# A change to a kernel

A Trainium2 kernel in raw Bass. Each change is traced through the code before it is run; then its result is given, and at the end why.

## The inputs

From the reference program:

~~~python
kernel_name = 'mk_flamingo_gated_d2_seqx_r8_4f32b3'
~~~

The reference program's inputs, by name, type and shape:

~~~text
x: float32 [16, 256, 128]
ctx_512: float32 [16, 1601, 64]
g_xattn: float32 [2]
g_ffn: float32 [2]
L0_xattn_Wk: float32 [128, 128]
L0_xattn_bk: float32 [128]
L0_xattn_Wq: float32 [128, 128]
L0_xattn_bq: float32 [128]
L0_xattn_Wv: float32 [128, 128]
L0_xattn_bv: float32 [128]
L0_xattn_Wck: float32 [64, 128]
L0_xattn_bck: float32 [128]
L0_xattn_Wcq: float32 [128, 128]
L0_xattn_bcq: float32 [128]
L0_xattn_Wcv: float32 [64, 128]
L0_xattn_bcv: float32 [128]
L0_xattn_Wp: float32 [128, 128]
L0_xattn_bp: float32 [128]
L0_ffn_norm1_w: float32 [128]
L0_ffn_w1: float32 [512, 128]
L0_ffn_act_scale: float32 [1]
L0_ffn_act_bias: float32 [1]
L0_ffn_norm2_w: float32 [512]
L0_ffn_w2: float32 [128, 512]
L1_xattn_Wq: float32 [128, 128]
L1_xattn_bq: float32 [128]
L1_xattn_Wk: float32 [64, 128]
L1_xattn_bk: float32 [128]
L1_xattn_Wv: float32 [64, 128]
L1_xattn_bv: float32 [128]
L1_xattn_Wo: float32 [128, 128]
L1_xattn_bo: float32 [128]
L1_ffn_router_w: float32 [8, 128]
L1_ffn_gate_w: float32 [8, 128, 256]
L1_ffn_gate_b: float32 [8, 256]
L1_ffn_up_w: float32 [8, 128, 256]
L1_ffn_up_b: float32 [8, 256]
L1_ffn_down_w: float32 [8, 256, 128]
L1_ffn_down_b: float32 [8, 128]
~~~

## The kernel

This version passes the check below. Parts that the changes do not touch are left out, as marked.

~~~python
from contextlib import ExitStack
import numpy as np
import concourse.bass as bass
from concourse import mybir
F32 = mybir.dt.float32
BF16 = mybir.dt.bfloat16
ALU = mybir.AluOpType
ACT = mybir.ActivationFunctionType
AX_X = mybir.AxisListType.X
P = 128
NB = 16
T = 256
QT = T // P
C = 128
H = 16
D = C // H
NK = 1601
# ... lines 18 to 23 left out
NE = 8
FF = 256
FT = FF // P
QUADS = 4
HQ = H // QUADS
PARTS = 3
TERMS = PARTS * PARTS * D
ROWS = TERMS + PARTS
# ... lines 32 to 35 left out
EPS_LN, EPS_NORM, EPS_Q = 1e-5, 1e-8, 1e-5
CHUNK = 512
CHUNKS = [(c * CHUNK, min(CHUNK, NK - c * CHUNK)) for c in range(4)]
# ... lines 39 to 44 stand in the diff
        self.tiles = KT if cross else QT
        self.maxima = HQ * QT * (4 if cross else 1)
        self.tile0, self.mx0, self.cross_number = tile0, mx0, cross_number
def plan():
    jobs, tile, mx, xn = [[], []], 0, 0, 0
    for layer in range(2):
        for quad in range(QUADS):
            for cross in ((True, False) if layer == 0 else (True,)):
                j = Job(cross, layer, quad, sum(map(len, jobs)), tile, mx, xn)
                jobs[layer].append(j)
                tile, mx, xn = tile + j.tiles, mx + j.maxima, xn + cross
    return jobs, tile, mx, xn
JOBS, TILES, MAXIMA, CROSSES = plan()
NJ = sum(map(len, JOBS))
assert TILES % P_RING == 0 and TILES % ST_RING == 0 and MAXIMA % MX_RING == 0 and NJ % 2 == 0
def share(job, slots, slot):
    return range(job.maxima * slot // slots, job.maxima * (slot + 1) // slots)
def misc_order():
    out = []
    def context(layer):
        for what in ("ctxT", "key", "val"):
            out.extend(f"{what}{layer}.{c}" for c in range(4))
    def attention(layer):
        jobs = JOBS[layer]
        out.append(f"nT{jobs[0].number}")
        for n, job in enumerate(jobs):
            for slot in range(job.tiles):
                if slot == 1 and n:
                    out.append(f"Y{jobs[n - 1].number}")
                if slot == min(4, job.tiles - 1) and n + 1 < len(jobs):
                    out.append(f"nT{jobs[n + 1].number}")
        out.append(f"Y{jobs[-1].number}")
        out.extend([f"yT{layer}", f"proj{layer}"])
    context(0)
    out.extend(["xT0", "qc0", "q0", "k0", "v0"])
    attention(0)
    out.extend(["a1T", "hid.0", "hid.1", "a2T.0", "a2T.1", "ffn"])
    context(1)
    out.extend(["xT1", "qc1"])
    attention(1)
    out.extend(["xT2", "router", "prT"])
    for e in range(NE):
        out.extend([f"gate{e}", f"up{e}", f"down{e}"])
    out.append("downb")
    return {name: n for n, name in enumerate(out)}
MISC = misc_order()
NM = len(MISC)
# ... lines 92 to 107 left out
def flamingo_gated_blocks(nc, w, x_d, ctx_d, out_d):
# ... lines 109 to 112 left out
    with ExitStack() as stack:
# ... lines 114 to 139 left out
        wide_b = sb("wide_b", [P, 2, HID])
# ... lines 141 to 151 left out
        gate = sb("gate", [P, NE, FF])
        up = sb("up", [P, NE, FF])
        down = sb("down", [P, NE * FT, C])
# ... lines 155 to 162 left out
        kpart = [sb(f"kpart{i}", [P, NK], BF16) for i in range(PARTS)]
# ... lines 164 to 171 left out
        qpart = sb("qpart", [P, 3, PARTS, T], BF16)
# ... lines 173 to 182 left out
        probs = sb("probs", [P, P_RING, HQ * T])
# ... lines 184 to 187 left out
        npart = sb("npart", [P, 2, QT, PARTS, HQ], BF16)
        nT = sb("nT", [PARTS * HQ, 2, T], BF16)
# ... lines 190 to 214 left out
        ST = [stack.enter_context(nc.psum_tensor(f"ST{i}", [P, 2 * CHUNK], F32)) for i in range(ST_RING)]
        MX = [stack.enter_context(nc.psum_tensor(f"MX{i}", [P, CHUNK], F32)) for i in range(MX_RING)]
# ... lines 217 to 223 left out
        misc_full = sem("misc_full")
        misc_free = sem("misc_free")
        ctx_in, x_in, stored = sem("ctx_in"), sem("x_in"), sem("stored")
        kparts_ready = sem("kparts_ready")
        kx_in = [sem(f"kx_in{g}") for g in range(QUADS)]
        q_in = [sem(f"q_in{i}") for i in range(4)]
        qparts_ready = sem("qparts_ready")
        quad_scored = sem("quad_scored")
        self_scored = sem("self_scored")
        mean_ready, rstd_ready, xn_ready = sem("mean_ready"), sem("rstd_ready"), sem("xn_ready")
        mx_full, mx_free = sem("mx_full"), sem("mx_free")
        nm_ready, nparts_ready = sem("nm_ready"), sem("nparts_ready")
        max_in = [sem(f"max_in{i}") for i in range(2)]
        st_full, exp_done, masked, probs_free = sem("st_full"), sem("exp_done"), sem("masked"), sem("probs_free")
        yt_ready, y_ready = sem("yt_ready"), sem("y_ready")
        xb_ready = sem("xb_ready")
# ... lines 240 to 250 stand in the diff
        def use(b, name):
            return NM * b + MISC[name] + 1
        loads = [
# ... lines 254 to 270 left out
            (gate[:, :, :], w["L1_ffn_gate_w"].rearrange("e d f -> d e f")),
            (up[:, :, :], w["L1_ffn_up_w"].rearrange("e d f -> d e f")),
            (down[:, :, :], w["L1_ffn_down_w"].rearrange("e (t p) d -> p (e t) d", p=P)),
# ... lines 274 to 277 left out
        LOADED = 16 * len(loads)
        POOL_SET, DVE_SET, ACT_SET, PE_SET = 9, 6, 4, 2
# ... lines 280 to 305 stand in the diff
                        for r in range(PARTS):
# ... lines 307 to 324 stand in the diff
                    for i in range(PARTS):
# ... lines 326 to 347 stand in the diff
                send_queries(b, 0, QX[0], False)
                send_queries(b, 1, QS, False)
                send_queries(b, 2, KS, True)
                for job in JOBS[0]:
                    send_maximum(b, job)
                load_context(b, 1)
                send_keys(b, 1)
# ... lines 355 to 364 stand in the diff
            g = nc.gpsimd
            link(g.memset(ident[:, :], 0.0))
# ... lines 367 to 386 left out
            pool.wait_ge(pool_set, POOL_SET)
            pool.wait_ge(loaded, LOADED)
# ... lines 389 to 400 stand in the diff
                g.tensor_tensor(rms[:, site, :], rms[:, site, :], minus_half[:, 0:QT], ALU.pow).then_inc(rms_ready, 1)
# ... lines 402 to 428 stand in the diff
                link(g.tensor_copy(npart[:, k, :, 1, :], nres[:, k, :, :]))
                g.tensor_tensor(npart[:, k, :, 2, :], nres[:, k, :, :], npart[:, k, :, 1, :],
# ... lines 431 to 437 stand in the diff
                    v = v.rearrange("p (j q) -> p j q", j=HQ)[:, :, 0:P]
                else:
                    v = v[:, 0:HQ * P].rearrange("p (j q) -> p j q", j=HQ)
                g.affine_select(out=v, in_=v, pattern=[[0, HQ], [1, P]], compare_op=ALU.is_ge, fill=0.0, base=0,
                                channel_multiplier=-1).then_inc(masked, 1)
            def attention(b, layer):
                jobs = JOBS[layer]
                split_maximum(b, jobs[0])
                split_maximum(b, jobs[1])
                for n, job in enumerate(jobs):
                    if not job.cross:
                        for t in range(job.tiles):
                            mask_probs(b, job, t)
                    if n + 2 < len(jobs):
# ... lines 452 to 461 stand in the diff
                g.tensor_tensor(xb[:, layer, :, :], src[:, :, :], bb, ALU.add).then_inc(xb_ready, 1)
            with pool.Fori(0, NB) as b:
# ... lines 464 to 467 left out
                for which in range(3):
                    split_queries(b, which)
# ... lines 470 to 476 stand in the diff
                rsqrt_rms(b, 1)
                split_keys(b, 1)
# ... lines 479 to 485 left out
        def _(act):
            a = nc.scalar
            link = Link(act, act_step, ACT_STEPS)
            act.sem_inc(exp_done, ST_RING)
# ... lines 490 to 503 left out
            link(a.mul(down[:, :, :], down[:, :, :], tf_half[:, 0:1]))
            a.mul(down_b[:, :], down_b[:, :], tf[0:NE, 1:2]).then_inc(act_set, 1)
# ... lines 506 to 522 stand in the diff
                    filled(b, f"val{layer}.{c}")
                    t0, rows = 4 * c, (P if c < 3 else TAIL)
                    t1 = min(t0 + 4, KT)
                    a.copy(VX[layer][0:rows, t0:t1, :, 0:D],
                           MS[0:rows, 0:(t1 - t0) * C].rearrange("p (t h d) -> p t h d", h=H, d=D)).then_inc(misc_free, 1)
            def turned(b, name, dst, src):
                filled(b, name)
# ... lines 530 to 549 stand in the diff
                turn_maximum(b, jobs[0])
                for n, job in enumerate(jobs):
                    for t in range(job.tiles):
# ... lines 553 to 560 stand in the diff
                            take_values(b, jobs[n - 1])
                        if t == min(4, job.tiles - 1) and n + 1 < len(jobs):
                            turn_maximum(b, jobs[n + 1])
                take_values(b, jobs[-1])
            with act.Fori(0, NB) as b:
# ... lines 566 to 568 left out
                queries(b, 0, "qc0", 0)
                queries(b, 1, "q0", 1)
# ... lines 571 to 584 stand in the diff
                for t in range(QT):
                    turned(b, f"a2T.{t}", a2T[:, t, :, :], MSB[:, 0:HID].rearrange("p (k q) -> p k q", k=HT))
                context(b, 1)
                turned(b, "xT1", xnT[:, 1, :], MS[:, 0:T])
                queries(b, 3, "qc1", 3)
# ... lines 590 to 596 stand in the diff
                    filled(b, f"gate{e}")
                    for t in range(FT):
# ... lines 599 to 601 left out
                    last.then_inc(misc_free, 1)
                link.end_turn()
        @block.vector
        def _(dve):
            v = nc.vector
            link = Link(dve, dve_step, DVE_STEPS)
            dve.sem_inc(mx_free, MX_RING)
# ... lines 609 to 627 left out
            def layer_norm(b, site, src):
                for t in range(QT):
                    s = v.bn_stats(stats[:, site, t, :], src[:, t, :])
                link(s)
                stand_alone(dve)
# ... lines 633 to 646 stand in the diff
                else:
                    t = n % QT
                    keys = (t + 1) * P
                    stand_alone(dve)
                    ins = v.tensor_tensor_reduce(out=mxs[:, 0:keys], in0=bank[:, 0:keys], in1=causal[:, 2 * P - keys:2 * P],
                                                 scale=1.0, scalar=LOWEST, op0=ALU.add, op1=ALU.max,
# ... lines 653 to 663 stand in the diff
                                    negate=True).then_inc(nm_ready, 1)
                else:
# ... lines 666 to 672 stand in the diff
                v.tensor_tensor(dst[:, :, job.quad * HQ:(job.quad + 1) * HQ, :], y[:, :, :, 0:D],
                                rden[:, :, :].unsqueeze(3).broadcast_to([P, QT, HQ, D]), ALU.mult).then_inc(misc_free, 1)
            def attention(b, layer):
                jobs = JOBS[layer]
                for job in jobs[0:2]:
                    for n in range(job.maxima):
                        maximum(b, job, n)
                    negate_maximum(b, job)
                for n, job in enumerate(jobs):
                    for t in range(job.tiles):
                        if n + 2 < len(jobs):
                            for m in share(jobs[n + 2], job.tiles, t):
                                maximum(b, jobs[n + 2], m)
                        if t == 1 and n:
                            divide(b, jobs[n - 1])
                    if n + 2 < len(jobs):
# ... lines 689 to 699 stand in the diff
                link(v.reciprocal(qs[:, site, :], amax[:, site, :]))
                link(v.tensor_scalar(qs[:, site, :], qs[:, site, :], 127.0, None, ALU.mult))
                back = wstat[:, 0:1] if site == 0 else ma2t[:, 0:1]
                v.tensor_scalar(dq[:, site, :], amax[:, site, :], 1.0 / 127.0, back, ALU.mult, ALU.mult)
                for t in range(QT):
                    s = v.tensor_scalar(xh[:, t, :], xh[:, t, :], qs[:, site, t:t + 1], MAGIC, ALU.mult, ALU.add)
# ... lines 706 to 719 stand in the diff
                src = pr
                for n in range(2):
# ... lines 722 to 731 left out
                link(v.tensor_tensor(pr[:, :, :], pr[:, :, :], hot[:, 0, :, :], ALU.mult))
                link(v.tensor_reduce(r1[:, 1, :], pr[:, :, :], AX_X, ALU.add))
# ... lines 734 to 799 stand in the diff
        @block.tensor
        def _(pe):
            t_ = nc.tensor
            pe.sem_inc(probs_free, P_RING)
            pe.sem_inc(quad_scored, QUADS)
# ... lines 805 to 815 left out
            t_.transpose(ST[1][:, CHUNK:CHUNK + 2 * NE * FT], bias_rows[:, :],
                         ident[0:2 * NE * FT, 0:2 * NE * FT]).then_inc(pe_set, 1)
# ... lines 818 to 826 stand in the diff
                    for t in range(4 * c, min(4 * c + 4, KT)):
                        n = P if t < FULL else TAIL
                        last = t_.transpose(MS[0:CC, (t % 4) * P:(t % 4) * P + n], ctx[0:n, t * CC:(t + 1) * CC], ident[0:n, 0:n])
                    last.then_inc(misc_full, 1)
                for c, (at, n) in enumerate(CHUNKS):
                    open_misc(b, f"key{layer}.{c}")
                    t_.matmul(MS[:, 0:n], wck[layer][:, :], ctxT[:, at:at + n], start=True, stop=True).then_inc(misc_full, 1)
                for c in range(len(CHUNKS)):
# ... lines 835 to 839 left out
                    last.then_inc(misc_full, 1)
            def turn_tokens(b, name, src):
                for t in range(QT):
                    last = t_.transpose(MS[:, t * P:(t + 1) * P], src[:, t, :], ident[:, :])
                last.then_inc(misc_full, 1)
            def by_channel(b, name, weight, site):
                open_misc(b, name)
                t_.matmul(MS[:, 0:T], weight[:, :], xnT[:, site, :], start=True, stop=True).then_inc(misc_full, 1)
            def maximum(b, job, n):
# ... lines 849 to 860 stand in the diff
                    rhs = KX[0:TERMS, h, at:at + keys]
                else:
                    j, t = n // QT, n % QT
                    h, keys, q = job.quad * HQ + j, (t + 1) * P, QS
                    rhs = KS[0:TERMS, h, 0:keys]
# ... lines 866 to 872 stand in the diff
                                        npart[:, job.number % 2, t, :, :].rearrange("p r h -> p (r h)"), ident_b[:, :])
                last.then_inc(misc_full, 1)
# ... lines 875 to 882 stand in the diff
                        n, lo, q, keys = (P if t < FULL else TAIL), 0, QX[job.layer], KX
                    else:
                        n, lo, q, keys = P, t * P, QS, KS
                    last = t_.matmul(ST[k % ST_RING][0:n, j * (T - lo):(j + 1) * (T - lo)], keys[:, h, t * P:t * P + n],
                                     q[:, h, lo:T], start=True, stop=True)
                last.then_inc(st_full, 1)
# ... lines 889 to 899 stand in the diff
                for j in range(HQ):
                    h = job.quad * HQ + j
                    last = t_.matmul(PV[32 * j:32 * j + D + 1, lo:T], vals[0:n, t, h, :],
                                     probs[0:n, k % P_RING, j * (T - lo):(j + 1) * (T - lo)],
                                     start=(t == 0), stop=(t == job.tiles - 1))
                    if t == job.tiles - 1 and j == 0:
                        last.then_inc(quad_scored if job.cross else self_scored, 1)
# ... lines 907 to 913 stand in the diff
            def attention(b, layer):
                jobs = JOBS[layer]
                for job in jobs[0:2]:
                    for n in range(job.maxima):
                        maximum(b, job, n)
                turn_maximum(b, jobs[0])
                before = None
                for n, job in enumerate(jobs):
                    for t in range(job.tiles):
                        score(b, job, t)
                        if before is not None:
                            values(b, *before)
                        before = (job, t)
                        if n + 2 < len(jobs):
                            for m in share(jobs[n + 2], job.tiles, t):
# ... lines 929 to 931 left out
                        if t == min(4, job.tiles - 1) and n + 1 < len(jobs):
                            turn_maximum(b, jobs[n + 1])
                values(b, *before)
# ... lines 935 to 941 stand in the diff
                    last = t_.matmul(MS[:, t * C:(t + 1) * C], yT[:, t * P:(t + 1) * P], (wo1 if layer else wp0)[:, :],
                                     start=True, stop=True)
                last.then_inc(misc_full, 1)
# ... lines 945 to 951 stand in the diff
                by_channel(b, "k0", wk0, 0)
                open_misc(b, "v0")
                for t in range(QT):
                    last = t_.matmul(MS[:, t * C:(t + 1) * C], xnT[:, 0, t * P:(t + 1) * P], wv0[:, :], start=True, stop=True)
# ... lines 956 to 962 stand in the diff
                for t in range(QT):
                    open_misc(b, f"hid.{t}")
# ... lines 965 to 971 stand in the diff
                open_misc(b, "ffn")
                for t in range(QT):
                    for k in range(HT):
                        last = t_.matmul(MS[:, t * C:(t + 1) * C], a2T[:, t, k, :], t2T[:, k, :], start=(k == 0),
                                         stop=(k == HT - 1))
# ... lines 977 to 988 stand in the diff
                    last = t_.matmul(MS[:, t * NE:(t + 1) * NE], xnT[:, 2, t * P:(t + 1) * P], rwT[:, :], start=True, stop=True)
                last.then_inc(misc_full, 1)
# ... lines 991 to 993 left out
                last.then_inc(misc_full, 1)
                for e in range(NE):
                    for name, weight in (("gate", gate), ("up", up)):
# ... lines 997 to 1000 left out
                        last.then_inc(misc_full, 1)
                    open_misc(b, f"down{e}")
                    for t in range(QT):
                        for f in range(FT):
                            last = t_.matmul(MS[:, t * C:(t + 1) * C], hh[:, f, t * P:(t + 1) * P],
                                             down[:, e * FT + f, :], start=(f == 0), stop=(f == FT - 1))
                    last.then_inc(misc_full, 1)
                open_misc(b, "downb")
                for t in range(QT):
                    last = t_.matmul(MS[:, t * C:(t + 1) * C], prT[:, t * P:(t + 1) * P], down_b[:, :], start=True, stop=True)
                last.then_inc(misc_full, 1)
# ... lines 1012 to 1034 left out
~~~

## The check

Each version is built for the chip and then run in the instruction-level simulator with its race detector on. The run must end, and the outputs must be finite and agree with the reference within bounds. A version can fail by a data race, a semaphore race, a deadlock, NaN or inf, wrong values, a read of memory that it has not written, or a refusal by the build. The simulator fills memory that was never written with NaN and refuses most reads of bytes that still belong to an earlier tile.

## Change 1, to the kernel above

~~~diff
--- before.py
+++ after.py
@@ -39,6 +39,7 @@
 MXW = [401, 401, 401, 398]
 MX0 = [0, 401, 802, 1203]
 P_RING, ST_RING, MX_RING = 2, 2, 2
+BASE = 1
 class Job:
     def __init__(self, cross, layer, quad, number, tile0, mx0, cross_number):
         self.cross, self.layer, self.quad, self.number = cross, layer, quad, number
@@ -240,11 +241,16 @@
         ssq_ready, rms_ready = sem("ssq_ready"), sem("rms_ready")
         a1_ready, a2_ready, sq_ready, h2_ready = sem("a1_ready"), sem("a2_ready"), sem("sq_ready"), sem("h2_ready")
         lg_ready, e_ready, wts_ready = sem("lg_ready"), sem("e_ready"), sem("wts_ready")
+        counted = [misc_full, misc_free, ctx_in, x_in, stored, kparts_ready, *kx_in, *q_in, qparts_ready, quad_scored,
+                   self_scored, mean_ready, rstd_ready, xn_ready, mx_full, mx_free, nm_ready, nparts_ready, *max_in,
+                   st_full, exp_done, masked, probs_free, yt_ready, y_ready, xb_ready, ssq_ready, rms_ready, a1_ready,
+                   a2_ready, sq_ready, h2_ready, lg_ready, e_ready, wts_ready]
         key_rows = nc.dram_tensor("key_rows", [2, PARTS, P, NK], BF16, kind="Internal").ap()
         query_rows = nc.dram_tensor("query_rows", [4, PARTS, P, T], BF16, kind="Internal").ap()
         max_rows = nc.dram_tensor("max_rows", [2, PARTS * HQ, T], BF16, kind="Internal").ap()
         key_out, max_out = sem("key_out"), [sem(f"max_out{i}") for i in range(2)]
         q_out = [sem(f"q_out{i}") for i in range(4)]
+        counted += [key_out, *max_out, *q_out]
         block = stack.enter_context(nc.Block())
         def stand_alone(eng):
             eng.sem_inc(passed, 1)
@@ -280,26 +286,28 @@
         SENT = 16 * PARTS * PARTS
         @block.sync
         def _(sp):
+            for s in counted:
+                sp.sem_inc(s, BASE)
             for dst, src in loads:
                 sp.dma_start(dst, src).then_inc(loaded, 16)
             sp.wait_ge(pool_set, POOL_SET)
             def load_context(b, layer):
-                sp.wait_ge(misc_full, use(b, "ctxT0.3") if layer else NM * b)
+                sp.wait_ge(misc_full, (use(b, "ctxT0.3") if layer else NM * b) + BASE)
                 stand_alone(sp)
                 sp.dma_start(ctx[:, 0:FULL * CC], ctx_main[b]).then_inc(ctx_in, 16)
                 sp.dma_start(ctx[0:TAIL, FULL * CC:KT * CC], ctx_tail[b]).then_inc(ctx_in, 16)
             def send_keys(b, layer):
-                sp.wait_ge(kparts_ready, len(CHUNKS) * (2 * b + layer + 1))
+                sp.wait_ge(kparts_ready, len(CHUNKS) * (2 * b + layer + 1) + BASE)
                 stand_alone(sp)
                 for g in range(QUADS):
-                    sp.wait_ge(kx_in[g], SENT * (2 * b + layer))
+                    sp.wait_ge(kx_in[g], SENT * (2 * b + layer) + BASE)
                     stand_alone(sp)
                 for i in range(PARTS):
                     sp.dma_start(key_rows[layer, i], kpart[i][:, :]).then_inc(key_out, 16)
-                sp.wait_ge(key_out, 16 * PARTS * (2 * b + layer + 1))
+                sp.wait_ge(key_out, 16 * PARTS * (2 * b + layer + 1) + BASE)
                 stand_alone(sp)
                 for g in range(QUADS):
-                    sp.wait_ge(quad_scored, CROSSES * b + layer * QUADS + g + 1)
+                    sp.wait_ge(quad_scored, CROSSES * b + layer * QUADS + g + 1 + BASE)
                     stand_alone(sp)
                     for i in range(PARTS):
                         src = key_rows[layer, i, g * HQ * D:(g + 1) * HQ * D, :].rearrange("(h d) n -> d h n", d=D)
@@ -307,18 +315,18 @@
                             row = (i * PARTS + r) * D
                             sp.dma_start(KX[row:row + D, g * HQ:(g + 1) * HQ, :], src).then_inc(kx_in[g], 16)
             def send_queries(b, which, dst, key_side):
-                sp.wait_ge(qparts_ready, 4 * b + which + 1)
-                stand_alone(sp)
-                sp.wait_ge(q_in[which], SENT * b)
+                sp.wait_ge(qparts_ready, 4 * b + which + 1 + BASE)
+                stand_alone(sp)
+                sp.wait_ge(q_in[which], SENT * b + BASE)
                 stand_alone(sp)
                 sp.dma_start(query_rows[which].rearrange("r p n -> p r n"), qpart[:, which % 3, :, :]).then_inc(q_out[which], 16)
-                sp.wait_ge(q_out[which], 16 * b + 16)
+                sp.wait_ge(q_out[which], 16 * b + 16 + BASE)
                 stand_alone(sp)
                 if which in (1, 2):
-                    sp.wait_ge(self_scored, QUADS * b)
+                    sp.wait_ge(self_scored, QUADS * b + BASE)
                     stand_alone(sp)
                 else:
-                    sp.wait_ge(quad_scored, CROSSES * b + (QUADS if which == 3 else 0))
+                    sp.wait_ge(quad_scored, (CROSSES * b + (QUADS if which == 3 else 0)) + BASE)
                     stand_alone(sp)
                 for j in range(PARTS):
                     src = query_rows[which, j].rearrange("(h d) n -> d h n", d=D)
@@ -326,22 +334,22 @@
                         row = ((j * PARTS + i) if key_side else (i * PARTS + j)) * D
                         sp.dma_start(dst[row:row + D, :, :], src).then_inc(q_in[which], 16)
             def send_maximum(b, job):
-                sp.wait_ge(misc_free, use(b, f"nT{job.number}"))
+                sp.wait_ge(misc_free, use(b, f"nT{job.number}") + BASE)
                 stand_alone(sp)
                 k, before = job.number % 2, NJ // 2 * b + job.number // 2
                 q = QX[job.layer] if job.cross else QS
-                sp.wait_ge(max_in[k], 16 * before)
+                sp.wait_ge(max_in[k], 16 * before + BASE)
                 stand_alone(sp)
                 sp.dma_start(max_rows[k], nT[:, k, :]).then_inc(max_out[k], 16)
-                sp.wait_ge(max_out[k], 16 * before + 16)
+                sp.wait_ge(max_out[k], 16 * before + 16 + BASE)
                 stand_alone(sp)
                 sp.dma_start(q[TERMS:ROWS, job.quad * HQ:(job.quad + 1) * HQ, :],
                              max_rows[k].rearrange("(r h) n -> r h n", h=HQ)).then_inc(max_in[k], 16)
             with sp.Fori(0, NB) as b:
                 load_context(b, 0)
-                sp.wait_ge(xb_ready, 2 * b)
-                stand_alone(sp)
-                sp.wait_ge(xn_ready, 4 * b)
+                sp.wait_ge(xb_ready, 2 * b + BASE)
+                stand_alone(sp)
+                sp.wait_ge(xn_ready, 4 * b + BASE)
                 stand_alone(sp)
                 sp.dma_start(x0[:, :, :], x_v[b]).then_inc(x_in, 16)
                 send_keys(b, 0)
@@ -355,10 +363,10 @@
                 send_queries(b, 3, QX[1], False)
                 for job in JOBS[1]:
                     send_maximum(b, job)
-                sp.wait_ge(misc_free, use(b, "downb"))
+                sp.wait_ge(misc_free, use(b, "downb") + BASE)
                 stand_alone(sp)
                 sp.dma_start(out_v[b], acc[:, :, :]).then_inc(stored, 16)
-            sp.wait_ge(stored, 16 * NB)
+            sp.wait_ge(stored, 16 * NB + BASE)
         @block.gpsimd
         def _(pool):
             link = Link(pool, pool_step, POOL_STEPS, lambda: stand_alone(pool))
@@ -389,12 +397,12 @@
             pool.wait_ge(act_set, ACT_SET)
             pool.wait_ge(dve_set, DVE_SET)
             def rsqrt_norm(b, site):
-                pool.wait_ge(mean_ready, 4 * b + site + 1)
+                pool.wait_ge(mean_ready, 4 * b + site + 1 + BASE)
                 stand_alone(pool)
                 link(g.tensor_scalar(rstd[:, site, :], mv[:, site, :, 1], EPS_LN, 1.0, ALU.add, ALU.mult))
                 g.tensor_tensor(rstd[:, site, :], rstd[:, site, :], minus_half[:, 0:QT], ALU.pow).then_inc(rstd_ready, 1)
             def rsqrt_rms(b, site):
-                pool.wait_ge(ssq_ready, 2 * b + site + 1)
+                pool.wait_ge(ssq_ready, 2 * b + site + 1 + BASE)
                 stand_alone(pool)
                 link(g.tensor_scalar(rms[:, site, :], ssq[:, site, :], 1.0 / (HID if site else C), EPS_NORM,
                                      ALU.mult, ALU.add))
@@ -402,27 +410,27 @@
             def split_keys(b, layer):
                 for c, (at, n) in enumerate(CHUNKS):
                     s = slice(at, at + n)
-                    pool.wait_ge(misc_free, use(b, f"key{layer}.{c}"))
+                    pool.wait_ge(misc_free, use(b, f"key{layer}.{c}") + BASE)
                     stand_alone(pool)
                     link(g.tensor_tensor(kres[:, 0:n], kf[:, 0:n], kpart[0][:, s], ALU.subtract))
                     link(g.tensor_copy(kpart[1][:, s], kres[:, 0:n]))
                     g.tensor_tensor(kpart[2][:, s], kres[:, 0:n], kpart[1][:, s], ALU.subtract).then_inc(kparts_ready, 1)
-                    pool.wait_ge(kparts_ready, len(CHUNKS) * (2 * b + layer) + c + 1)
+                    pool.wait_ge(kparts_ready, len(CHUNKS) * (2 * b + layer) + c + 1 + BASE)
                     stand_alone(pool)
             def split_queries(b, which):
-                pool.wait_ge(misc_free, use(b, ("qc0", "q0", "k0", "qc1")[which]))
+                pool.wait_ge(misc_free, use(b, ("qc0", "q0", "k0", "qc1")[which]) + BASE)
                 stand_alone(pool)
                 w = which % 3
                 link(g.tensor_tensor(qres[:, :], qf[:, which % 2, :], qpart[:, w, 0, :], ALU.subtract))
                 link(g.tensor_copy(qpart[:, w, 1, :], qres[:, :]))
                 g.tensor_tensor(qpart[:, w, 2, :], qres[:, :], qpart[:, w, 1, :], ALU.subtract).then_inc(qparts_ready, 1)
-                pool.wait_ge(qparts_ready, 4 * b + which + 1)
+                pool.wait_ge(qparts_ready, 4 * b + which + 1 + BASE)
                 stand_alone(pool)
             def split_maximum(b, job):
                 k = job.number % 2
-                pool.wait_ge(nm_ready, NJ * b + job.number + 1)
+                pool.wait_ge(nm_ready, NJ * b + job.number + 1 + BASE)
                 stand_alone(pool)
-                pool.wait_ge(misc_full, use(b, f"nT{job.number - 2}") if job.number >= 2 else NM * b)
+                pool.wait_ge(misc_full, (use(b, f"nT{job.number - 2}") if job.number >= 2 else NM * b) + BASE)
                 stand_alone(pool)
                 link(g.tensor_copy(npart[:, k, :, 0, :], nm[:, k, :, :]))
                 link(g.tensor_tensor(nres[:, k, :, :], nm[:, k, :, :], npart[:, k, :, 0, :], ALU.subtract))
@@ -431,7 +439,7 @@
                                 ALU.subtract).then_inc(nparts_ready, 1)
             def mask_probs(b, job, t):
                 k = job.tile0 + t
-                pool.wait_ge(exp_done, TILES * b + k + 1 + ST_RING)
+                pool.wait_ge(exp_done, TILES * b + k + 1 + ST_RING + BASE)
                 stand_alone(pool)
                 v = probs[:, k % P_RING, :]
                 if t == 0:
@@ -452,10 +460,10 @@
                         split_maximum(b, jobs[n + 2])
             def residual_bias(b, layer):
                 if layer == 0:
-                    pool.wait_ge(x_in, 16 * b + 16)
+                    pool.wait_ge(x_in, 16 * b + 16 + BASE)
                     stand_alone(pool)
                 else:
-                    pool.wait_ge(misc_free, use(b, "ffn"))
+                    pool.wait_ge(misc_free, use(b, "ffn") + BASE)
                     stand_alone(pool)
                 src = x2 if layer else x0
                 bb = bp[layer][:, :].unsqueeze(1).broadcast_to([P, QT, C])
@@ -470,7 +478,7 @@
                 attention(b, 0)
                 rsqrt_norm(b, 1)
                 rsqrt_rms(b, 0)
-                pool.wait_ge(sq_ready, b + 1)
+                pool.wait_ge(sq_ready, b + 1 + BASE)
                 stand_alone(pool)
                 g.tensor_scalar(h2[:, :, :], h2[:, :, :], act_s[:, 0:1], act_b[:, 0:1], ALU.mult,
                                 ALU.add).then_inc(h2_ready, 1)
@@ -506,17 +514,17 @@
             a.mul(ma2t[:, :], wstat[:, 1:2], tf[:, 0:1]).then_inc(act_set, 1)
             act.wait_ge(act_set, ACT_SET)
             def filled(b, name):
-                act.wait_ge(misc_full, use(b, name))
+                act.wait_ge(misc_full, use(b, name) + BASE)
             def context(b, layer):
                 for c, (at, n) in enumerate(CHUNKS):
                     filled(b, f"ctxT{layer}.{c}")
                     a.copy(ctxT[0:CC, at:at + n], MS[0:CC, 0:n]).then_inc(misc_free, 1)
                 for c, (at, n) in enumerate(CHUNKS):
                     filled(b, f"key{layer}.{c}")
-                    act.wait_ge(kparts_ready, len(CHUNKS) * (2 * b + layer) + c)
+                    act.wait_ge(kparts_ready, len(CHUNKS) * (2 * b + layer) + c + BASE)
                     if c == 0:
                         for g in range(QUADS):
-                            act.wait_ge(kx_in[g], SENT * (2 * b + layer))
+                            act.wait_ge(kx_in[g], SENT * (2 * b + layer) + BASE)
                     a.copy(kf[:, 0:n], MS[:, 0:n])
                     a.copy(kpart[0][:, at:at + n], MS[:, 0:n]).then_inc(misc_free, 1)
                 for c in range(len(CHUNKS)):
@@ -530,20 +538,20 @@
                 a.copy(dst, src).then_inc(misc_free, 1)
             def queries(b, which, name, bias):
                 filled(b, name)
-                act.wait_ge(qparts_ready, 4 * b + max(which - 1, 0))
-                act.wait_ge(q_in[which], SENT * b)
+                act.wait_ge(qparts_ready, 4 * b + max(which - 1, 0) + BASE)
+                act.wait_ge(q_in[which], SENT * b + BASE)
                 if which in (0, 3):
-                    act.wait_ge(q_in[3 - which], SENT * (b + (which == 3)))
+                    act.wait_ge(q_in[3 - which], SENT * (b + (which == 3)) + BASE)
                 v = bias_col[:, bias:bias + 1]
                 a.activation(qf[:, which % 2, :], MS[:, 0:T], ACT.Identity, bias=v)
                 a.activation(qpart[:, which % 3, 0, :], MS[:, 0:T], ACT.Identity, bias=v).then_inc(misc_free, 1)
             def turn_maximum(b, job):
                 filled(b, f"nT{job.number}")
-                act.wait_ge(max_in[job.number % 2], 16 * (NJ // 2 * b + job.number // 2))
+                act.wait_ge(max_in[job.number % 2], 16 * (NJ // 2 * b + job.number // 2) + BASE)
                 a.copy(nT[:, job.number % 2, :], MSB[0:PARTS * HQ, 0:T]).then_inc(misc_free, 1)
             def take_values(b, job):
-                act.wait_ge(probs_free, TILES * b + job.tile0 + job.tiles + P_RING)
-                act.wait_ge(misc_full, use(b, f"Y{job.number - 2}") if job.number >= 2 else NM * b)
+                act.wait_ge(probs_free, TILES * b + job.tile0 + job.tiles + P_RING + BASE)
+                act.wait_ge(misc_full, (use(b, f"Y{job.number - 2}") if job.number >= 2 else NM * b) + BASE)
                 a.copy(yt[:, job.number % 2, :], PV[:, 0:T]).then_inc(yt_ready, 1)
             def attention(b, layer):
                 jobs = JOBS[layer]
@@ -553,8 +561,8 @@
                         k = job.tile0 + t
                         rows = TAIL if job.cross and t == FULL else P
                         cols = HQ * T if job.cross or t == 0 else HQ * P
-                        act.wait_ge(st_full, TILES * b + k + 1)
-                        act.wait_ge(probs_free, TILES * b + k + 1)
+                        act.wait_ge(st_full, TILES * b + k + 1 + BASE)
+                        act.wait_ge(probs_free, TILES * b + k + 1 + BASE)
                         a.activation(probs[0:rows, k % P_RING, 0:cols], ST[k % ST_RING][0:rows, 0:cols],
                                      ACT.Exp).then_inc(exp_done, 1)
                         if t == 0 and n:
@@ -571,14 +579,14 @@
                 queries(b, 2, "k0", 2)
                 attention(b, 0)
                 turned(b, "yT0", yT[:, :], MS[:, 0:T])
-                act.wait_ge(xn_ready, 4 * b + 2)
+                act.wait_ge(xn_ready, 4 * b + 2 + BASE)
                 for t in range(QT):
                     sq = a.activation(h2[:, t, 0:C], xn[:, 1, t, :], ACT.Square, accum_out=ssq[:, 0, t:t + 1])
                 sq.then_inc(ssq_ready, 1)
                 turned(b, "a1T", a1T[:, :], MSB[:, 0:T])
-                act.wait_ge(misc_free, use(b, "hid.1"))
+                act.wait_ge(misc_free, use(b, "hid.1") + BASE)
                 a.activation(h2[:, :, :], hr[:, :, :], ACT.Square).then_inc(sq_ready, 1)
-                act.wait_ge(h2_ready, b + 1)
+                act.wait_ge(h2_ready, b + 1 + BASE)
                 for t in range(QT):
                     sq = a.activation(hr[:, t, :], h2[:, t, :], ACT.Square, accum_out=ssq[:, 1, t:t + 1])
                 sq.then_inc(ssq_ready, 1)
@@ -590,7 +598,7 @@
                 attention(b, 1)
                 turned(b, "yT1", yT[:, :], MS[:, 0:T])
                 turned(b, "xT2", xnT[:, 2, :], MS[:, 0:T])
-                act.wait_ge(lg_ready, b + 1)
+                act.wait_ge(lg_ready, b + 1 + BASE)
                 a.activation(lg[:, :, :], lg[:, :, :], ACT.Exp).then_inc(e_ready, 1)
                 turned(b, "prT", prT, MS[0:NE, 0:T])
                 for e in range(NE):
@@ -633,14 +641,14 @@
                 for t in range(QT):
                     s = v.bn_aggr(mv[:, site, t, :], stats[:, site, t, :])
                 s.then_inc(mean_ready, 1)
-                dve.wait_ge(rstd_ready, 4 * b + site + 1)
+                dve.wait_ge(rstd_ready, 4 * b + site + 1 + BASE)
                 for t in range(QT):
                     s = v.tensor_scalar(xn[:, site % 2, t, :], src[:, t, :], mv[:, site, t, 0:1], rstd[:, site, t:t + 1],
                                         ALU.subtract, ALU.mult)
                 s.then_inc(xn_ready, 1)
             def maximum(b, job, n):
                 k = job.mx0 + n
-                dve.wait_ge(mx_full, MAXIMA * b + k + 1)
+                dve.wait_ge(mx_full, MAXIMA * b + k + 1 + BASE)
                 bank = MX[k % MX_RING]
                 if job.cross:
                     ins = v.reduce_max(mx[:, job.number % 2, n:n + 1], bank[:, 0:MXW[n % 4]], AX_X)
@@ -653,11 +661,11 @@
                                                  accum_out=mx[:, job.number % 2, n:n + 1])
                 ins.then_inc(mx_free, 1)
                 if not job.cross:
-                    dve.wait_ge(mx_free, MAXIMA * b + k + 1 + MX_RING)
+                    dve.wait_ge(mx_free, MAXIMA * b + k + 1 + MX_RING + BASE)
             def negate_maximum(b, job):
                 k = job.number % 2
-                dve.wait_ge(mx_free, MAXIMA * b + job.mx0 + job.maxima + MX_RING)
-                dve.wait_ge(nparts_ready, NJ * b + max(job.number - 1, 0))
+                dve.wait_ge(mx_free, MAXIMA * b + job.mx0 + job.maxima + MX_RING + BASE)
+                dve.wait_ge(nparts_ready, NJ * b + max(job.number - 1, 0) + BASE)
                 out = nm[:, k, :, :].rearrange("p t h -> p h t")
                 if job.cross:
                     v.tensor_reduce(out, mx[:, k, :].rearrange("p (h t c) -> p h t c", h=HQ, t=QT), AX_X, ALU.max,
@@ -666,7 +674,7 @@
                     v.tensor_scalar(out, mx[:, k, 0:HQ * QT].rearrange("p (h t) -> p h t", t=QT), -1.0, None,
                                     ALU.mult).then_inc(nm_ready, 1)
             def divide(b, job):
-                dve.wait_ge(misc_full, use(b, f"Y{job.number}"))
+                dve.wait_ge(misc_full, use(b, f"Y{job.number}") + BASE)
                 y = MS[:, 0:QT * P].rearrange("p (t j r) -> p t j r", t=QT, j=HQ)
                 link(v.reciprocal(rden[:, :, :], y[:, :, :, D]))
                 dst = yx[job.layer] if job.cross else ys
@@ -689,11 +697,11 @@
                         negate_maximum(b, jobs[n + 2])
                 divide(b, jobs[-1])
             def project(b, layer, dst):
-                dve.wait_ge(misc_full, use(b, f"proj{layer}"))
-                dve.wait_ge(xb_ready, 2 * b + layer + 1)
+                dve.wait_ge(misc_full, use(b, f"proj{layer}") + BASE)
+                dve.wait_ge(xb_ready, 2 * b + layer + 1 + BASE)
                 v.tensor_tensor(dst[:, :, :], MS[:, 0:T].rearrange("p (t c) -> p t c", t=QT), xb[:, layer, :, :],
                                 ALU.add).then_inc(misc_free, 1)
-                dve.wait_ge(misc_free, use(b, f"proj{layer}"))
+                dve.wait_ge(misc_free, use(b, f"proj{layer}") + BASE)
             def quantise(b, site, xh, q, ready):
                 link(v.tensor_reduce(amax[:, site, :], xh, AX_X, ALU.max, apply_absolute_value=True))
                 link(v.tensor_scalar(amax[:, site, :], amax[:, site, :], EPS_Q, None, ALU.max))
@@ -706,14 +714,14 @@
                 link(s)
                 v.tensor_scalar(q, xh, MAGIC, None, ALU.subtract).then_inc(ready, 1)
             def route(b):
-                dve.wait_ge(misc_full, use(b, "router"))
+                dve.wait_ge(misc_full, use(b, "router") + BASE)
                 L = MS[:, 0:QT * NE].rearrange("p (t e) -> p t e", t=QT)
                 def wide(ap):
                     return ap.unsqueeze(2).broadcast_to([P, QT, NE])
                 index = index_score[:, :].unsqueeze(1).broadcast_to([P, QT, NE])
                 link(v.tensor_reduce(r1[:, 0, :], L, AX_X, ALU.max))
                 v.tensor_tensor(lg[:, :, :], L, wide(r1[:, 0, :]), ALU.subtract).then_inc(lg_ready, 1)
-                dve.wait_ge(e_ready, b + 1)
+                dve.wait_ge(e_ready, b + 1 + BASE)
                 link(v.tensor_reduce(r1[:, 1, :], lg[:, :, :], AX_X, ALU.add))
                 link(v.reciprocal(r1[:, 2, :], r1[:, 1, :]))
                 link(v.tensor_tensor(pr[:, :, :], lg[:, :, :], wide(r1[:, 2, :]), ALU.mult))
@@ -734,66 +742,66 @@
                 link(v.tensor_scalar(r1[:, 1, :], r1[:, 1, :], 1e-9, None, ALU.add))
                 link(v.reciprocal(r1[:, 2, :], r1[:, 1, :]))
                 v.tensor_tensor(wts[:, :, :], pr[:, :, :], wide(r1[:, 2, :]), ALU.mult).then_inc(misc_free, 1)
-                dve.wait_ge(misc_free, use(b, "router"))
+                dve.wait_ge(misc_free, use(b, "router") + BASE)
             with dve.Fori(0, NB) as b:
                 link.start_turn(b)
-                dve.wait_ge(x_in, 16 * b + 16)
+                dve.wait_ge(x_in, 16 * b + 16 + BASE)
                 layer_norm(b, 0, x0)
-                dve.wait_ge(misc_full, use(b, "v0"))
+                dve.wait_ge(misc_full, use(b, "v0") + BASE)
                 for t in range(QT):
                     s = v.tensor_tensor(VS[:, t, :, 0:D], MS[:, t * C:(t + 1) * C].rearrange("p (h d) -> p h d", d=D),
                                         bv0[:, :].rearrange("p (h d) -> p h d", d=D), ALU.add)
                 s.then_inc(misc_free, 1)
                 attention(b, 0)
-                dve.wait_ge(misc_free, use(b, f"Y{JOBS[0][-1].number}"))
+                dve.wait_ge(misc_free, use(b, f"Y{JOBS[0][-1].number}") + BASE)
                 v.tensor_tensor(yx[0][:, :, :, :], yx[0][:, :, :, :], ys[:, :, :, :], ALU.add).then_inc(y_ready, 1)
                 project(b, 0, x1)
                 layer_norm(b, 1, x1)
-                dve.wait_ge(rms_ready, 2 * b + 1)
+                dve.wait_ge(rms_ready, 2 * b + 1 + BASE)
                 for t in range(QT):
                     s = v.scalar_tensor_tensor(out=xh1[:, t, :], in0=xn[:, 1, t, :], scalar=rms[:, 0, t:t + 1],
                                                in1=nw1[:, :], op0=ALU.mult, op1=ALU.mult)
                 link(s)
                 quantise(b, 0, xh1[:, :, :], a1[:, :, :], a1_ready)
                 for t in range(QT):
-                    dve.wait_ge(misc_full, use(b, f"hid.{t}"))
+                    dve.wait_ge(misc_full, use(b, f"hid.{t}") + BASE)
                     v.tensor_scalar(hr[:, t, :], MS[:, :], 0.0, dq[:, 0, t:t + 1], ALU.max, ALU.mult).then_inc(misc_free, 1)
-                dve.wait_ge(rms_ready, 2 * b + 2)
+                dve.wait_ge(rms_ready, 2 * b + 2 + BASE)
                 for t in range(QT):
                     s = v.scalar_tensor_tensor(out=hr[:, t, :], in0=h2[:, t, :], scalar=rms[:, 1, t:t + 1],
                                                in1=nw2[:, :], op0=ALU.mult, op1=ALU.mult)
                 link(s)
                 quantise(b, 1, hr[:, :, :], a2[:, :, :], a2_ready)
-                dve.wait_ge(misc_full, use(b, "ffn"))
+                dve.wait_ge(misc_full, use(b, "ffn") + BASE)
                 for t in range(QT):
                     s = v.scalar_tensor_tensor(out=x2[:, t, :], in0=MS[:, t * C:(t + 1) * C], scalar=dq[:, 1, t:t + 1],
                                                in1=x1[:, t, :], op0=ALU.mult, op1=ALU.add)
                 s.then_inc(misc_free, 1)
-                dve.wait_ge(misc_free, use(b, "ffn"))
+                dve.wait_ge(misc_free, use(b, "ffn") + BASE)
                 layer_norm(b, 2, x2)
                 attention(b, 1)
                 project(b, 1, x3)
                 layer_norm(b, 3, x3)
                 route(b)
                 for e in range(NE):
-                    dve.wait_ge(misc_free, use(b, f"gate{e}"))
+                    dve.wait_ge(misc_free, use(b, f"gate{e}") + BASE)
                     link(v.scalar_tensor_tensor(out=tg, in0=tg, scalar=1.0, in1=gb,
                                                 op0=ALU.add, op1=ALU.mult))
-                    dve.wait_ge(misc_full, use(b, f"up{e}"))
+                    dve.wait_ge(misc_full, use(b, f"up{e}") + BASE)
                     for t in range(FT):
                         n = NE * FT + e * FT + t
                         s = v.scalar_tensor_tensor(out=hh[:, t, :], in0=MS[:, t * T:(t + 1) * T],
                                                    scalar=bias_gu[:, n:n + 1], in1=tg[:, t, :], op0=ALU.add, op1=ALU.mult)
                     s.then_inc(misc_free, 1)
-                    dve.wait_ge(misc_full, use(b, f"down{e}"))
+                    dve.wait_ge(misc_full, use(b, f"down{e}") + BASE)
                     src = acc if e else x3
                     for t in range(QT):
                         s = v.scalar_tensor_tensor(out=acc[:, t, :], in0=MS[:, t * C:(t + 1) * C],
                                                    scalar=wts[:, t, e:e + 1], in1=src[:, t, :], op0=ALU.mult, op1=ALU.add)
                     s.then_inc(misc_free, 1)
-                    dve.wait_ge(misc_free, use(b, f"down{e}"))
-                dve.wait_ge(misc_full, use(b, "downb"))
-                dve.wait_ge(stored, 16 * b)
+                    dve.wait_ge(misc_free, use(b, f"down{e}") + BASE)
+                dve.wait_ge(misc_full, use(b, "downb") + BASE)
+                dve.wait_ge(stored, 16 * b + BASE)
                 v.tensor_tensor(acc[:, :, :], MS[:, 0:T].rearrange("p (t c) -> p t c", t=QT), acc[:, :, :],
                                 ALU.add).then_inc(misc_free, 1)
                 link.end_turn()
@@ -818,9 +826,9 @@
             pe.wait_ge(dve_set, DVE_SET)
             pe.wait_ge(act_set, ACT_SET)
             def open_misc(b, name):
-                pe.wait_ge(misc_free, NM * b + MISC[name])
+                pe.wait_ge(misc_free, NM * b + MISC[name] + BASE)
             def context(b, layer):
-                pe.wait_ge(ctx_in, 32 * (2 * b + layer + 1))
+                pe.wait_ge(ctx_in, 32 * (2 * b + layer + 1) + BASE)
                 for c in range(len(CHUNKS)):
                     open_misc(b, f"ctxT{layer}.{c}")
                     stand_alone(pe)
@@ -849,12 +857,12 @@
                 k = job.mx0 + n
                 if n == 0:
                     if job.cross:
-                        pe.wait_ge(kx_in[job.quad], SENT * (2 * b + job.layer + 1))
-                        pe.wait_ge(q_in[3 if job.layer else 0], SENT * b + SENT)
+                        pe.wait_ge(kx_in[job.quad], SENT * (2 * b + job.layer + 1) + BASE)
+                        pe.wait_ge(q_in[3 if job.layer else 0], SENT * b + SENT + BASE)
                     elif job.quad == 0:
-                        pe.wait_ge(q_in[1], SENT * b + SENT)
-                        pe.wait_ge(q_in[2], SENT * b + SENT)
-                pe.wait_ge(mx_free, MAXIMA * b + k + 1)
+                        pe.wait_ge(q_in[1], SENT * b + SENT + BASE)
+                        pe.wait_ge(q_in[2], SENT * b + SENT + BASE)
+                pe.wait_ge(mx_free, MAXIMA * b + k + 1 + BASE)
                 if job.cross:
                     j, t, c = n // (QT * 4), n // 4 % QT, n % 4
                     h, keys, at, q = job.quad * HQ + j, MXW[c], MX0[c], QX[job.layer]
@@ -866,7 +874,7 @@
                 t_.matmul(MX[k % MX_RING][:, 0:keys], q[0:TERMS, h, t * P:(t + 1) * P], rhs, start=True,
                           stop=True).then_inc(mx_full, 1)
             def turn_maximum(b, job):
-                pe.wait_ge(nparts_ready, NJ * b + job.number + 1)
+                pe.wait_ge(nparts_ready, NJ * b + job.number + 1 + BASE)
                 open_misc(b, f"nT{job.number}")
                 for t in range(QT):
                     last = t_.transpose(MSB[0:PARTS * HQ, t * P:(t + 1) * P],
@@ -875,8 +883,8 @@
             def score(b, job, t):
                 k = job.tile0 + t
                 if t == 0:
-                    pe.wait_ge(max_in[job.number % 2], 16 * (NJ // 2 * b + job.number // 2 + 1))
-                pe.wait_ge(exp_done, TILES * b + k + 1)
+                    pe.wait_ge(max_in[job.number % 2], 16 * (NJ // 2 * b + job.number // 2 + 1) + BASE)
+                pe.wait_ge(exp_done, TILES * b + k + 1 + BASE)
                 for j in range(HQ):
                     h = job.quad * HQ + j
                     if job.cross:
@@ -889,11 +897,11 @@
             def values(b, job, t):
                 k = job.tile0 + t
                 if t == 0:
-                    pe.wait_ge(yt_ready, NJ * b + job.number)
+                    pe.wait_ge(yt_ready, NJ * b + job.number + BASE)
                 if job.cross:
-                    pe.wait_ge(exp_done, TILES * b + k + 1 + ST_RING)
+                    pe.wait_ge(exp_done, TILES * b + k + 1 + ST_RING + BASE)
                 else:
-                    pe.wait_ge(masked, QUADS * QT * b + job.quad * QT + t + 1)
+                    pe.wait_ge(masked, QUADS * QT * b + job.quad * QT + t + 1 + BASE)
                 n = TAIL if job.cross and t == FULL else P
                 lo = 0 if job.cross else t * P
                 vals = VX[job.layer] if job.cross else VS
@@ -907,7 +915,7 @@
                 last.then_inc(probs_free, 1)
             def turn_values(b, job):
                 open_misc(b, f"Y{job.number}")
-                pe.wait_ge(yt_ready, NJ * b + job.number + 1)
+                pe.wait_ge(yt_ready, NJ * b + job.number + 1 + BASE)
                 for t in range(QT):
                     last = t_.transpose(MS[:, t * P:(t + 1) * P], yt[:, job.number % 2, t * P:(t + 1) * P], ident[:, :])
                 last.then_inc(misc_full, 1)
@@ -935,7 +943,7 @@
                 turn_values(b, jobs[-1])
                 open_misc(b, f"yT{layer}")
                 if layer == 0:
-                    pe.wait_ge(y_ready, b + 1)
+                    pe.wait_ge(y_ready, b + 1 + BASE)
                 turn_tokens(b, f"yT{layer}", yx[layer][:, :, :, :].rearrange("p t h d -> p t (h d)"))
                 open_misc(b, f"proj{layer}")
                 for t in range(QT):
@@ -945,7 +953,7 @@
             with pe.Fori(0, NB) as b:
                 context(b, 0)
                 open_misc(b, "xT0")
-                pe.wait_ge(xn_ready, 4 * b + 1)
+                pe.wait_ge(xn_ready, 4 * b + 1 + BASE)
                 turn_tokens(b, "xT0", xn[:, 0, :, :])
                 by_channel(b, "qc0", wcq0, 0)
                 by_channel(b, "q0", wq0, 0)
@@ -956,7 +964,7 @@
                 last.then_inc(misc_full, 1)
                 attention(b, 0)
                 open_misc(b, "a1T")
-                pe.wait_ge(a1_ready, b + 1)
+                pe.wait_ge(a1_ready, b + 1 + BASE)
                 for t in range(QT):
                     last = t_.transpose(MSB[:, t * P:(t + 1) * P], a1[:, t, :], ident_b[:, :])
                 last.then_inc(misc_full, 1)
@@ -965,7 +973,7 @@
                     t_.matmul(MS[:, :], a1T[:, t * P:(t + 1) * P], t1T[:, :], start=True, stop=True).then_inc(misc_full, 1)
                 for t in range(QT):
                     open_misc(b, f"a2T.{t}")
-                    pe.wait_ge(a2_ready, b + 1)
+                    pe.wait_ge(a2_ready, b + 1 + BASE)
                     for k in range(HT):
                         last = t_.transpose(MSB[:, k * P:(k + 1) * P], a2[:, t, k * P:(k + 1) * P], ident_b[:, :])
                     last.then_inc(misc_full, 1)
@@ -977,12 +985,12 @@
                 last.then_inc(misc_full, 1)
                 context(b, 1)
                 open_misc(b, "xT1")
-                pe.wait_ge(xn_ready, 4 * b + 3)
+                pe.wait_ge(xn_ready, 4 * b + 3 + BASE)
                 turn_tokens(b, "xT1", xn[:, 0, :, :])
                 by_channel(b, "qc1", wq1, 1)
                 attention(b, 1)
                 open_misc(b, "xT2")
-                pe.wait_ge(xn_ready, 4 * b + 4)
+                pe.wait_ge(xn_ready, 4 * b + 4 + BASE)
                 turn_tokens(b, "xT2", xn[:, 1, :, :])
                 open_misc(b, "router")
                 for t in range(QT):
~~~

### Trace

1. Hunks in order.
 - `BASE = 1` is a new module constant.
 - `counted` lists the loop counters, and `counted += [key_out, *max_out, *q_out]` adds the DRAM round-trip ones.
 - `sync` opens with `for s in counted: sp.sem_inc(s, BASE)`. Its context, key, query, maximum, x and store waits gain `+ BASE`.
 - gpsimd: `mean_ready`, `ssq_ready`, `misc_free`, `kparts_ready`, `qparts_ready`, `nm_ready`, `misc_full`, `exp_done`, `x_in` and `sq_ready` waits gain it.
 - scalar: `filled`, `context`, `queries`, `turn_maximum`, `take_values`, the exp loop, `xn_ready`, `h2_ready`, `lg_ready` and the `hid.1` wait gain it.
 - - vector: `rstd_ready`, `mx_full`, `mx_free`, `nparts_ready`, `x_in`, `xb_ready`, `rms_ready`, `e_ready`, `stored` and all `misc_*` waits gain it.
 - tensor: `open_misc`, `ctx_in`, `kx_in`, `q_in`, `mx_free`, `nparts_ready`, `max_in`, `exp_done`, `yt_ready`, `masked`, `y_ready`, `xn_ready`, `a1_ready` and `a2_ready` waits gain it.
 - No buffer, bank, shape or index changes.

2. Is each shifted semaphore in the list? The waited names are those of step 1 plus `key_out`, `q_out`, `max_out`, `self_scored`, `quad_scored`, `probs_free` and `st_full`. Each stands in `counted` or in the `+=` line. `wts_ready` is listed but no printed line waits on it, so an extra count there is harmless. No shifted wait lacks its increment, which would have been a deadlock.

3. Is any listed semaphore waited on without the shift, hence one count early? The unshifted printed waits are on `pool_set`, `loaded`, `act_set` and `dve_set`, none of which is listed. `stand_alone` uses `passed`, also unlisted. The passages left out (464 to 467, 479 to 485, 997 to 1000) cannot be read; the printed helpers `filled`, `open_misc` and `rsqrt_norm` carry the shift themselves.

4. Is an increment doubled? `sp.sem_inc` stands before `sp.Fori`, so it runs once. At b=0, `ctx_in` is 1, then 33 after two loads, and PE waits `32 * 1 + 1` = 33. At b=7, layer 1, it waits 32·16+1 = 513. At b=15, layer 1, it waits 32·32+1 = 1025, and the total is 1 + 32·32 = 1025. The last wait on `stored` is 257 = 1 + 16·16. The totals agree.

5. Operator precedence: `use(...) if layer else NM * b` is put in parentheses before `+ BASE` in `load_context`, `split_maximum` and `take_values`, and so is the `quad_scored` sum in `send_queries`. Both branches shift. `max(job.number - 1, 0) + BASE` also shifts outside the max.

6. Waits formerly for 0 now need 1. At b=0 `load_context` waits `misc_full >= 1`, which SP's own earlier increment supplies. `send_keys` waits `kx_in[g] >= 1`, and `send_queries` waits `q_in >= 1` and `self_scored >= 1`, from the same loop. ACT's `kparts_ready >= 1` at c=0 and `q_in[3] >= 1`, DVE's `nparts_ready >= 1` and `stored >= 1`, and PE's `yt_ready >= 1` and `open_misc` at 1 are supplied by SP as well. SP waits for nobody before that loop, so no cycle arises.

7. Could a real producer's increment stand in for the base one, letting a wait pass early? Such an increment would have to come before SP's. PE enters the loop behind `ctx_in >= 33`, whose DMAs SP issues after all the base increments. DVE enters behind `x_in >= 17`. ACT's first loop wait is `misc_full >= 2`, which needs PE's first transpose. Pool's `misc_free` waits in `split_keys` and `split_queries` follow ACT, and its `mean_ready >= 2` and `x_in >= 17` follow DVE or SP. So every in-loop producer is ordered after the whole SP loop.

8. The setup increments are different: `act.sem_inc(exp_done, ST_RING)`, `dve.sem_inc(mx_free, MX_RING)`, `pe.sem_inc(probs_free, P_RING)` and `pe.sem_inc(quad_scored, QUADS)` are unordered with SP's increment of 1. Take `exp_done`. At k=0 PE waits for 2, at k=1 for 3. With ACT first, 3 is reached by SP's increment; with SP first, by ACT's. Is that a wait that different increments can meet? PE passed `act_set`, which ACT raises after its increment, and `ctx_in >= 33`, which follows SP's. Both are therefore already in the value 3 before PE reaches the wait. At k=2 the wait is 4, and only the first Exp can give it.

9. The same for `mx_free`: PE waits 2, then 3, then 4. DVE's 2 lies behind `dve_set` and SP's 1 behind `ctx_in`, and value 4 needs the first reduction. DVE's own wait in `negate_maximum` for the first job is 32+2+1 = 35, its full sum. For `probs_free`, ACT waits 2 at k=0; PE's 2 precedes the `misc_full` increments that ACT has consumed. `take_values` for job 0 waits 13+2+1 = 16, which is the setup sum 3 plus 13 tiles.

10. `quad_scored` is waited on by SP itself: 2, 3, 4, 5 at b=0, layer 0. Before it stands `kparts_ready >= 5`, a chain Pool ← ACT ← PE, and PE's 4 precedes that chain. Value 5 is present. Layer 1, g=0 waits 6, which needs the first cross job's last-tile increment, as the count without the base also requires. At b=1, layer 0, g=0 waits 8+1+1 = 10 = 5 plus 5 crosses, which is the first layer-1 job of the earlier trip, the last reader of that quad of `KX`. The protection is unchanged.

11. `masked` at quad 0, t=0 waits 2, met by SP's 1 plus the first mask. `max_in[0]` for job 0 waits 17 = 1+16; at b=1 job 0 waits 16·7+1 = 113, and six jobs per slot per turn give 1+96+16 = 113. SENT is 144: PE first waits for 145 on `kx_in`.

12. DMA counters now start from 1. The Trainium skill's "DMA: Bandwidth & Descriptors" asks that a DMA's semaphore be 0 at first DMA use, with waits for multiples of 16. Does the offset weaken a wait? Its reason for the multiples of 16 is that only the full 16 means landed. The wait `x_in >= 17` with one non-DMA count present still needs all 16. `key_out >= 145 - 96 = 49` needs 1+48, all three stores. The arithmetic is sound; whether a builder check enforces the zero start is not shown by any printed line. That is the residual risk.

13. Python scope: `rms_ready` and `wts_ready` exist before `counted`; `key_out`, `max_out` and `q_out` exist before `+=`. `s` in the SP loop shadows nothing there. `sp.sem_inc` is already used through `stand_alone(sp)`.

14. Weighing: the change is a uniform offset, supplied once and ordered before every in-loop increment. The riskiest new access is the pair of unordered setup increments on `exp_done`, closed by `pe.wait_ge(act_set, ACT_SET)` together with the `ctx_in` wait. Next comes the nonzero start of the DMA semaphores. A strict detector or builder rule could object to either, but the lines point to a pass.

Verdict before the run: it passes the check (chance of passing: 77 in 100).

### Result

The version passed the check.

## Why change 1 passed

A near version read memory that it had not written, or went out of bounds:

~~~text
RuntimeError: Attempt to read data for sbuf tensor wide_b (id: 36) accessed memory that's partially uninitialized
~~~

From that version to this one:

~~~diff
--- before.py
+++ after.py
@@ -479,5 +479,5 @@
                 rsqrt_norm(b, 1)
                 rsqrt_rms(b, 0)
-                pool.wait_ge(sq_ready, b + 1)
+                pool.wait_ge(sq_ready, b + 1 + BASE)
                 stand_alone(pool)
                 g.tensor_scalar(h2[:, :, :], h2[:, :, :], act_s[:, 0:1], act_b[:, 0:1], ALU.mult,
~~~

The shift holds only if every wait on a semaphore in `counted` carries it. SP raises `sq_ready` to 1 once, before its loop. At b=0 Pool's `pool.wait_ge(sq_ready, b + 1 + BASE)` therefore needs 2, and only ACT's `a.activation(h2[:, :, :], hr[:, :, :], ACT.Square).then_inc(sq_ready, 1)` supplies the second count.

The near version kept `b + 1`. Its threshold was 1, already met by SP, so the wait held nothing back. Pool's `g.tensor_scalar(h2[:, :, :], ...)` could then run once `rsqrt_rms(b, 0)` was satisfied. That helper waits for `ssq_ready`, by which time ACT has written only `h2[:, t, 0:C]`; the full-width Square comes later.

The message says `wide_b` was "partially uninitialized". The line that binds `h2` is not printed, but `wide_b` is `[P, 2, HID]`, so `h2` is likely a view of it, with its first C columns written. On later trips the old wait would be one count early as well: a stale read (not run).

The rule comes from the code, and the message confirms it: a base count added to a counter must be added to each threshold.

The trace in hindsight. Steps 2 and 3 decided it: every shifted semaphore is listed, and every printed unshifted wait is on an unlisted one. That sweep covers `sq_ready`, though the trace never recounted its threshold: 0+1+1 = 2 at b=0. Step 14 ranked `exp_done` riskiest, while the near run failed at `sq_ready`.

Step 12 is false in its derivation, "145 - 96 = 49": the line gives 16·3·1+1 = 49, and 145 belongs to `kx_in`. The other numbers recount correctly.

Step 3 left the omitted passages open, and step 7's order for Pool rests partly on them. The pass settles in the simulator step 12's doubt about a builder check on a nonzero DMA start, and step 14's about the detector. It does not settle the skill page's zero-start rule on a chip.

To carry over. When a base count is added to a set of semaphores, check each wait on each of them for the same shift; one left out passes a count early, and at the first trip may guard nothing. Recount the guard of any buffer whose earlier writer fills only part of it.
